# A change to a kernel

A Trainium2 kernel in raw Bass. Each change is traced through the code before it is run; then its result is given, and at the end why.

## The inputs

From the reference program:

~~~python
kernel_name = 'mk_adaln_attn_ffn_d1_seqx_r4_95f5b3'
~~~

The reference program's inputs, by name, type and shape:

~~~text
x: float32 [64, 64, 256]
condB_deltat: float32 [64]
itok_B_0_2: int32 [64]
L0_cond_amplitudes: float32 [64]
L0_cond_frequencies: float32 [64]
L0_attn_W_qkv: float32 [768, 256]
L0_attn_W_o: float32 [256, 256]
L0_attn_log_gamma: float32 [16]
L0_cond2_W1: float32 [256, 64]
L0_cond2_b1: float32 [64]
L0_cond2_v: float32 [64]
L0_ffn_clip_x: float32 [1]
L0_ffn_clip_down: float32 [1]
L0_ffn_w_gate: float32 [704, 256]
L0_ffn_w_up: float32 [704, 256]
L0_ffn_w_down: float32 [256, 704]
~~~

## The kernel

This version passes the check below. Parts that the changes do not touch are left out, as marked.

~~~python
from contextlib import ExitStack
import numpy as np
import concourse.bass as bass
from concourse import mybir
ALU = mybir.AluOpType
ACT = mybir.ActivationFunctionType
AX = mybir.AxisListType
F32 = mybir.dt.float32
BF16 = mybir.dt.bfloat16
I32 = mybir.dt.int32
I8 = mybir.dt.int8
RMAX = bass.bass_isa.ReduceOp.max
P = 128
B, S, D = 64, 64, 256
NH, DK = 16, 16
NA = 64
NI = 704
TOK = B * S
DC = D // P
HC = NH // DC
HW = D // 2
PP = 4
TG = PP * P
G = TOK // TG
NPAIR = TOK // P
IC = -(-NI // P)
LAST = IC - 1
IH = NI - LAST * P
TB = 1024
NB = TOK // TB
U = 2 * LAST + 1
LENT = (3, 7)
OWN = tuple(u for u in range(U) if u not in LENT)
TURN = [2 * i for i in range(LAST)] + [U - 1] + [2 * i + 1 for i in range(LAST)]
T_HALF = LAST + 1
T_LENT = (3, 4, 5)
QMAX = 127.0
LN_EPS = 1e-5
NEG = 1e30
TWO_PI = 2.0 * np.pi
# ... lines 41 to 43 left out
ROUND = 1.5 * 2.0**23
RSQRT_SEED = float(0x5F3759DF)
NEWTON = 3
def build(nc, x, deltat, kinds, amp, freq, w_qkv, w_o, log_gamma, w1, b1, v, clip_x, clip_down, w_gate, w_up, w_down, out):
    x_g = x.rearrange("b s d -> (b s) d").rearrange("(g p q) d -> g q p d", p=PP, q=P)
    out_c = out.rearrange("b s d -> (b s) d").rearrange("(n k q) d -> n q k d", k=2, q=P)
    x1_dram = nc.dram_tensor("x1_dram", [TOK, D], F32).ap()
    x1_g = x1_dram.rearrange("(g p q) d -> g q p d", p=PP, q=P)
    x1_c = x1_dram.rearrange("(n k q) d -> n q k d", k=2, q=P)
    with ExitStack() as ctx:
        def sb(name, shape, dt=F32):
            return ctx.enter_context(nc.sbuf_tensor(name, shape, dt))
        def sem(name):
            return ctx.enter_context(nc.semaphore(name))
        bank = [ctx.enter_context(nc.psum_tensor(f"bank{i}", [P, 512], F32)) for i in range(8)]
        arena = sb("arena", [P, NB * U * 512])
        at = [0]
        def carve(n):
            at[0] += n
            return arena[:, at[0] - n:at[0]]
        qblk = carve(DC * HC * TG).rearrange("p (c h t) -> p c h t", c=DC, h=HC)
        vpad = carve(PP * 2 * 512).rearrange("p (n b k) -> p n b k", n=PP, b=2)
        dec = carve(4 * 512).rearrange("p (i k) -> p i k", i=4)
        kT = carve(DC * TG).rearrange("p (c t) -> p c t", c=DC)
        ksq = carve(DC * TG).rearrange("p (c k) -> p c k", c=DC)
        xT = carve(DC * TG).rearrange("p (c t) -> p c t", c=DC)
        xrot = carve(PP * D).rearrange("p (n d) -> p n d", n=PP)
        x1T = carve(DC * TG).rearrange("p (c t) -> p c t", c=DC)
        yT = carve(2 * D).rearrange("p (r k) -> p r k", r=2)
        pT = carve(TG)
        tanhT = carve(TG)
        pblk = carve(PP * P).rearrange("p (n j) -> p n j", n=PP)
        rot = carve(2 * PP * HW).rearrange("p (r n d) -> p r n d", r=2, n=PP)
        hid = arena[:, :].rearrange("p (n k) -> p n k", k=512)
# ... lines 78 to 80 left out
        at_raw = [0]
        def raw(rows, cols, dt=F32):
            n = rows * cols * (1 if dt == I8 else 4) // 4
            at_raw[0] += n
            return pooled[:, at_raw[0] - n:at_raw[0]].bitcast(dt).rearrange("p (r d) -> p r d", r=rows)
# ... lines 86 to 93 left out
        early = xq_mem[:, :].bitcast(F32)
        mask = early[:, 0:NPAIR * S].rearrange("p (n l) -> p n l", n=NPAIR)
        decay = early[:, NPAIR * S:NPAIR * S + NH * S].rearrange("p (h t) -> p h t", h=NH)
        half_n = NPAIR // 2
        mask_t = early[:, 3072:4096].rearrange("p (n l) -> p n l", n=half_n)
        xin = sb("xin", [P, PP, D])
        xres = sb("xres", [P, PP, D])
        x1 = sb("x1", [P, PP, D])
        wT = sb("wT", [P, 3, DC, D])
        woT = sb("woT", [P, DC, D])
        w1_sb = sb("w1_sb", [P, DC, NA])
        b1_col = sb("b1_col", [NA, 1])
        v_col = sb("v_col", [NA, 1])
        v_rep = sb("v_rep", [P, S])
        gT = [sb(f"guT{i}", [P, DC, NI], BF16) for i in range(2)]
        gT5 = [sb(f"guT5{i}", [P, DC, 2, P], BF16) for i in range(2)]
        dT = sb("dT", [P, IC + 1, D], BF16)
        d_row = sb("d_row", [P, D])
        d_diag = sb("d_diag", [P, DC, P])
        ident = sb("ident", [P, P])
# ... lines 114 to 129 left out
        clip_s = sb("clip_s", [P, 3, 2])
        steps = sb("steps", [P, S])
        base = sb("base", [P, 5, S])
        cnt = sb("cnt", [P, NPAIR])
        var = sb("var", [P, DC, PP, HC])
        newton = sb("newton", [P, 3, DC * PP * HC])
        seed = sb("seed", [P, 2, DC * PP * HC], I32)
        rs = sb("rs", [P, PP, NH])
        rs_b = sb("rs_b", [P, 2, PP, NH])
        sm = sb("sm", [P, PP, S])
        ex = sb("ex", [P, PP, S])
        sm_c = sb("sm_c", [P, 4, PP])
        p_max = sb("p_max", [P, DC * G])
        x_sc = sb("x_sc", [P, 8])
        g_amax = sb("g_amax", [P, 2, IC])
        g_inv = sb("g_inv", [P, 2, IC])
        g_sc = sb("g_sc", [P, 2, IC])
        d_amax = sb("d_amax", [P, 3, DC])
        gu_x = sb("gu_x", [P, 2, IC])
        q8 = sb("q8", [P, 2, DC * 512], I8)
        silu = sb("silu", [P, 4, 512])
# ... lines 151 to 153 left out
        up = xin[:, :, :].rearrange("p n d -> p (n d)").rearrange("p (r k) -> p r k", r=2)
        q_a = silu[:, 3, :]
        h_max = sb("h_max", [P, NB, U])
        u_col = sb("u_col", [P, U])
        h_sc = sb("h_sc", [P, 8])
        k_col = sb("k_col", [P, IC])
        h8 = sb("h8", [P, U, 512], I8)
        early_t = h8[:, 0:8, :].rearrange("p u k -> p (u k)").bitcast(F32).rearrange("p (n l) -> p n l", n=half_n)
        ld_qkv, ld_o, ld_lg, ld_trig, ld_amp, ld_small, ld_d = sem("ld_qkv"), sem("ld_o"), sem("ld_lg"), sem("ld_trig"), sem("ld_amp"), sem("ld_small"), sem("ld_d")
        ld_gu = [sem("ld_gate"), sem("ld_up")]
        xin_in, xres_in, x1_out = sem("xin_in"), sem("xres_in"), sem("x1_out")
        pool_c, dve_c, act_c = sem("pool_chain"), sem("dve_chain"), sem("act_chain")
        consts = sem("consts")
        base_ok = sem("base_ok")
        zeros = sem("zeros")
        kinds_f = sem("kinds_f")
        masks_on = sem("masks_on")
        w_tr, w_ok, wk_ok = sem("w_tr"), sem("w_ok"), sem("wk_ok")
        ang_ok, trig_ok, pow_ok = sem("ang_ok"), sem("trig_ok"), sem("pow_ok")
        lg_abs, lg_exp, lg_one, lg_ln, lg_ok = (sem(n) for n in ("lg_abs", "lg_exp", "lg_one", "lg_ln", "lg_ok"))
        dec_arg, dec_exp, dec_ok = sem("dec_arg"), sem("dec_exp"), sem("dec_ok")
        g_sc_ok, d_sc_ok = sem("g_sc_ok"), sem("d_sc_ok")
        rot_c, rot_half, rot_done = sem("rot_chain"), sem("rot_half"), sem("rot_done")
        xT_tr, xT_ok = sem("xT_tr"), sem("xT_ok")
        k_mm, kT_ok, q_mm, qa_ok, q0_ok, q1_ok = (sem(n) for n in ("k_mm", "kT_ok", "q_mm", "qa_ok", "q0_ok", "q1_ok"))
        kn_tr, ksq_ok, v_mm, v_ok = sem("kn_tr"), sem("ksq_ok"), sem("v_mm"), sem("v_ok")
        attn_c, cond_c = sem("attn_chain"), sem("cond_chain")
        s_mm, dec_done, y_mm, yT_ok, o_mm, x1_done = (sem(n) for n in ("s_mm", "dec_done", "y_mm", "yT_ok", "o_mm", "x1_done"))
        x1T_tr, x1T_ok, w1_mm, tanh_ok, sv_mm = (sem(n) for n in ("x1T_tr", "x1T_ok", "w1_mm", "tanh_ok", "sv_mm"))
        s_sub, ex_ok, p_ok, p_tr, pT_ok, pl_mm, pl_cp, pl_ok = (sem(n) for n in ("s_sub", "ex_ok", "p_ok", "p_tr", "pT_ok", "pl_mm", "pl_cp", "pl_ok"))
        gu_int, gu_tr, gu_ok, d_int, d_tr, dT_ok, dg_ok, dr_mm, dr_ok = (
            sem(n) for n in ("gu_int", "gu_tr", "gu_ok", "d_int", "d_tr", "dT_ok", "dg_ok", "dr_mm", "dr_ok"))
        xm_ok, xm_all, xs_ok = sem("xm_ok"), sem("xm_all"), sem("xs_ok")
        q8_ok, xq_ok, xq0_ok, g_mm, u_mm, silu_ok = (sem(n) for n in ("q8_ok", "xq_ok", "xq0_ok", "g_mm", "u_mm", "silu_ok"))
        up_ok, h_ok, hl_ok = sem("up_ok"), sem("h_ok"), sem("hl_ok")
# ... lines 189 to 195 left out
        W_ORDER = [1, 0, 2, 3]
        TRIG, SMALL = 16 * 3, 16 * 6
        S_SEQ = [(0, 0), (1, 0), (0, 1), (1, 1), (2, 0), (2, 1), (3, 0), (3, 1)]
        S_SLOT = [0, 1, 2, 3, 0, 2, 1, 3]
        S_BANK = [7, 6, 4, 5]
        S_LAST = [max(i for i, (q, _) in enumerate(S_SEQ) if q == p) for p in range(PP)]
        def allowed(engine, link, i, scratch):
            m = mask[:, half_n * i:half_n * i + half_n, :]
            def by_kind(k):
                return kind[:, k, half_n * i:half_n * i + half_n].unsqueeze(2).to_broadcast([P, half_n, S])
            def cols(k):
                return base[:, k, :].unsqueeze(1).to_broadcast([P, half_n, S])
            link(engine.tensor_tensor(m, by_kind(0), cols(3), ALU.mult))
            link(engine.tensor_tensor(scratch, by_kind(1), cols(4), ALU.mult))
            link(engine.tensor_tensor(m, m, scratch, ALU.add))
            return engine.tensor_tensor(m, m, cols(2), ALU.add)
        def own(n, u):
            return len(OWN) * n + OWN.index(u) + 1
        def lent(n, u):
            return len(LENT) * n + LENT.index(u) + 1
        def made(engine, n, u):
            if u in OWN:
                engine.wait_ge(h_ok, own(n, u))
            else:
                engine.wait_ge(hl_ok, lent(n, u))
        def before(u):
            return (u - 4, False) if u >= 4 else (max(v for v in range(U) if v % 4 == u), True)
# ... lines 223 to 269 left out
        def _(pool):
            count = [0]
            def link(ins):
                count[0] += 1
                ins.then_inc(pool_c, 1)
                pool.wait_ge(pool_c, count[0])
# ... lines 276 to 297 left out
            def split_q(g):
                pool.wait_ge(qa_ok, g + 1)
                pool.tensor_tensor(qblk[:, 0, 0, :], q_a, hmask[:, 0:1].to_broadcast([P, TG]), ALU.mult).then_inc(q0_ok, 1)
                for h in range(1, HC):
                    pool.tensor_scalar(qblk[:, 0, h, :], q_a, hmask[:, h:h + 1], 1.0, ALU.mult, ALU.mult).then_inc(q0_ok, 1)
            def rotate(g):
# ... lines 304 to 312 left out
                pool.wait_ge(rot_c, 5 * g - 2)
                pool.tensor_tensor(xrot[:, :, 0:HW], rot[:, 0, :, :], rot[:, 1, :, :], ALU.subtract).then_inc(rot_half, 1)
                pool.wait_ge(rot_half, g)
                pool.tensor_tensor(rot[:, 0, :, :], xin[:, :, 0:HW], s, ALU.mult).then_inc(rot_c, 1)
                pool.tensor_tensor(rot[:, 1, :, :], xin[:, :, HW:D], c, ALU.mult).then_inc(rot_c, 1)
                pool.wait_ge(rot_c, 5 * g)
                pool.tensor_tensor(xrot[:, :, HW:D], rot[:, 0, :, :], rot[:, 1, :, :], ALU.add).then_inc(rot_done, 1)
            for b in range(2):
                half = slice(S * b, S * b + S)
# ... lines 322 to 325 left out
                link(pool.affine_select(out=base[half, 2, :], in_=base[half, 2, :], compare_op=ALU.not_equal, fill=0.0, base=0,
                                        pattern=[[1, S]], channel_multiplier=-1))
            pool.tensor_tensor(base[:, 3, :], base[:, 0, :], base[:, 2, :], ALU.subtract).then_inc(base_ok, 1)
            pool.tensor_tensor(base[:, 4, :], base[:, 1, :], base[:, 2, :], ALU.subtract).then_inc(base_ok, 1)
            pool.wait_ge(base_ok, 2)
            pool.wait_ge(dec_exp, 1)
            for b in range(2):
                half = slice(S * b, S * b + S)
                pool.affine_select(out=decay[half, :, :], in_=decay[half, :, :], compare_op=ALU.is_ge, fill=0.0, base=0,
                                   pattern=[[0, NH], [1, S]], channel_multiplier=-1).then_inc(dec_ok, 1)
                pool.wait_ge(dec_ok, b + 1)
            split_q(0)
# ... lines 338 to 345 left out
            with pool.Fori(1, G - 1) as g:
                split_q(g)
                rotate(g + 1)
            split_q(G - 1)
            pool.wait_ge(xm_ok, 1)
            pool.partition_all_reduce(x_sc[:, 1:2], x_sc[:, 0:1], P, RMAX).then_inc(xm_all, 1)
            with pool.Fori(0, NB) as n:
                for r, u in enumerate(LENT):
                    pool.wait_ge(up_ok, lent(n, u))
                    pool.tensor_tensor(hid[:, bass.ds(U * n + u, 1), :], up[:, r, :].unsqueeze(1), silu[:, u % 4, :].unsqueeze(1),
                                       ALU.mult).then_inc(hl_ok, 1)
            pool.wait_ge(hm_ok, 1)
            pool.partition_all_reduce(h_sc[:, 1:2], h_sc[:, 0:1], P, RMAX).then_inc(hm_all, 1)
            def add_up(n, tiles):
                for j in tiles:
                    pool.wait_ge(x1_in_ok[j], 16 * n + 16)
                    pool.wait_ge(sc_ok, 4 * n + j + 1)
                    pool.tensor_tensor(fin[:, j, :, :], fin[:, j, :, :], x1_in[:, j, :, :], ALU.add).then_inc(fin_ok[j], 1)
# ... lines 364 to 367 left out
        def _(act):
# ... lines 369 to 375 left out
            def weights(s, dst):
                act.wait_ge(w_tr, W_ORDER.index(s) + 1)
                act.activation(dst, bank[s][:, :].rearrange("p (c d) -> p c d", c=DC), ACT.Copy).then_inc(w_ok, 1)
            weights(0, wT[:, 0, :, :])
            count = [0]
            def link(ins):
                count[0] += 1
                ins.then_inc(act_c, 1)
                act.wait_ge(act_c, count[0])
            def integers(raw, ints_8, ints, inv, signal):
                for r in range(raw.shape[1]):
                    ins = act.activation(ints_8[:, r, :], raw[:, r, :], ACT.Identity, scale=inv[:, r:r + 1])
                link(ins)
                act.activation(ints, ints_8, ACT.Copy).then_inc(signal, 1)
            def body(g, attn, cond, first=False):
                c = g - 1
                if attn:
                    for k in range(DC):
                        act.wait_ge(xT_tr, DC * g + k + 1)
                        act.activation(xT[:, k, :], bank[k][:, :], ACT.Copy).then_inc(xT_ok, 1)
                if first:
                    weights(2, wT[:, 2, :, :])
# ... lines 398 to 400 left out
                if cond:
                    for k in range(DC):
                        act.wait_ge(x1T_tr, DC * c + k + 1)
                        act.activation(x1T[:, k, :], bank[2 + k][:, :], ACT.Copy).then_inc(x1T_ok, 1)
                if attn:
                    for k in range(DC):
                        act.wait_ge(k_mm, DC * g + k + 1)
                        act.activation(kT[:, k, :], bank[k][:, :], ACT.Copy).then_inc(kT_ok, 1)
                    act.wait_ge(q_mm, DC * g + 1)
                    act.activation(q_a, bank[4][:, :], ACT.Copy).then_inc(qa_ok, 1)
                    for k in range(DC):
                        act.wait_ge(kn_tr, DC * g + k + 1)
                        act.activation(ksq[:, k, :], bank[3 * (k + 1)][:, :], ACT.Square).then_inc(ksq_ok, 1)
                    act.wait_ge(q_mm, DC * g + DC)
                    for h in range(HC // 2):
                        act.activation(qblk[:, 1, h, :], bank[5][:, :], ACT.Identity, scale=hmask[:, h:h + 1]).then_inc(q1_ok, 1)
                if cond:
                    act.wait_ge(w1_mm, c + 1)
                    act.activation(tanhT[0:NA, :], bank[2][0:NA, :], ACT.Tanh, bias=b1_col[:, 0:1]).then_inc(tanh_ok, 1)
                if attn:
                    for h in range(HC // 2, HC):
# ... lines 422 to 425 left out
                def y_copy(p):
                    act.wait_ge(y_mm, PP * g + p + 1)
                    act.activation(yT[:, p % 2, :], bank[3 if p % 2 == 0 else 0][:, 0:D], ACT.Copy).then_inc(yT_ok, 1)
                if first:
                    act.wait_ge(ld_small, SMALL)
# ... lines 431 to 435 left out
                if cond:
                    act.wait_ge(p_tr, c + 1)
                    act.activation(pT, bank[2][:, :], ACT.Copy).then_inc(pT_ok, 1)
                if first:
                    act.wait_ge(g_sc_ok, 2)
# ... lines 441 to 445 left out
                if cond:
                    for k in range(DC):
                        act.wait_ge(pl_mm, DC * c + k + 1)
                        act.activation(pooledT[:, k, bass.ds(TG * c, TG)], bank[2 - k][:, :], ACT.Copy).then_inc(pl_cp, 1)
                if attn:
                    y_copy(2)
# ... lines 452 to 470 left out
            def quantize(i, k):
                act.activation(q8[:, k, :].rearrange("p (c t) -> p c t", c=DC), pooledT[:, :, bass.ds(512 * i, 512)],
                               ACT.Identity, scale=x_sc[:, 4:5]).then_inc(q8_ok, 1)
                act.wait_ge(q8_ok, i)
                act.activation(xq[:, :, bass.ds(512 * i, 512)], q8[:, k, :].rearrange("p (c t) -> p c t", c=DC),
                               ACT.Copy).then_inc(xq_ok, 1)
# ... lines 477 to 479 left out
            def gates(n, first, last):
                for u in range(U):
# ... lines 482 to 487 left out
                    if u in LENT:
                        act.wait_ge(u_mm, U * n + u + 1)
                        if not first:
                            act.wait_ge(hl_ok, lent(n - 1, u))
                        act.activation(up[:, LENT.index(u), :], bank[2 * (u % 4) + 1][:, :], ACT.Copy).then_inc(up_ok, 1)
                    if not last and u in (2, 6):
                        k = 0 if u == 2 else 1
# ... lines 495 to 502 left out
            def squeeze(n, first):
                for r, u in enumerate(TURN):
                    if first and r in T_LENT:
                        continue
                    if not first:
                        act.wait_ge(hq_ok, U * n + r + 1 - U)
                    act.activation(h8[:, r, :], hid[:, bass.ds(U * n + u, 1), :], ACT.Identity,
                                   scale=k_col[:, u // 2:u // 2 + 1]).then_inc(h8_ok, 1)
# ... lines 511 to 514 left out
        def _(pe):
# ... lines 516 to 522 left out
                last.then_inc(w_tr, 1)
            pe.wait_ge(ld_o, 16)
            for c in range(DC):
                for r in range(DC):
                    last = pe.transpose(bank[3][:, c * D + r * P:c * D + r * P + P], raw_o[:, r, c * P:c * P + P], ident[:, :])
            last.then_inc(w_tr, 1)
            pe.wait_ge(w_ok, 1)
            def scores(g, i):
                p, c = S_SEQ[i]
                if i == 0:
                    pe.wait_ge(q0_ok, HC * g + HC)
                elif i == 1:
                    pe.wait_ge(ksq_ok, DC * g + DC)
                elif i == 2:
                    pe.wait_ge(q1_ok, HC * g + HC)
                elif i >= 4:
                    pe.wait_ge(dec_done, 2 * PP * g + i - 3)
                for b in range(2):
                    t = p * P + b * S
                    last = pe.matmul(bank[S_BANK[i % 4]][S * b:S * b + S, :], kT[:, c, t:t + S], qblk[:, c, :, t:t + S],
                                     start=True, stop=True)
                last.then_inc(s_mm, 1)
            def values(g, p):
                pe.wait_ge(v_ok, 2 * PP * g + 2 * p + 2)
                pe.wait_ge(dec_done, 2 * PP * g + S_LAST[p] + 1)
                if p >= 2:
                    pe.wait_ge(yT_ok, PP * g + p - 1)
# ... lines 550 to 560 left out
                last.then_inc(y_mm, 1)
            def project(g, p, cond):
                pe.wait_ge(yT_ok, PP * g + p + 1)
                if p == 0:
# ... lines 565 to 574 left out
            def pool_rows(c, k):
                o = bank[2 - k]
                for p in range(PP):
                    last = pe.matmul(o[:, p * P:p * P + P], x1[:, p, k * P:k * P + P], pT[:, p * P:p * P + P], start=True, stop=True)
                last.then_inc(pl_mm, 1)
            def body(g, attn, cond, first):
                c = g - 1
                if attn:
                    pe.wait_ge(rot_done, g + 1)
                    for k in range(DC):
                        if first and k == 1:
                            pe.wait_ge(wk_ok, 1)
                        if not first and k == 0:
                            pe.wait_ge(yT_ok, PP * g)
# ... lines 589 to 594 left out
                    pe.wait_ge(x1_done, PP * c + PP)
                    pe.wait_ge(dr_ok, 1)
                    for k in range(DC):
                        for p in range(PP):
                            last = pe.transpose(bank[2 + k][:, p * P:p * P + P], x1[:, p, k * P:k * P + P], ident[:, :])
                        last.then_inc(x1T_tr, 1)
                def q_product(j):
                    for k in range(DC):
                        last = pe.matmul(bank[4 + j][:, :], wT[:, 0, k, j * P:j * P + P], xT[:, k, :], start=(k == 0), stop=(k == DC - 1))
                    last.then_inc(q_mm, 1)
                if attn:
                    pe.wait_ge(wk_ok, 1)
                    pe.wait_ge(xT_ok, DC * g + DC)
                    for j in range(DC):
                        for k in range(DC):
                            last = pe.matmul(bank[j][:, :], wT[:, 1, k, j * P:j * P + P], xT[:, k, :], start=(k == 0), stop=(k == DC - 1))
                        last.then_inc(k_mm, 1)
                    if not first:
                        pe.wait_ge(dec_done, 2 * PP * g)
                        pe.wait_ge(gu_ok, 12)
                    q_product(0)
                    if cond:
                        pe.wait_ge(x1T_ok, DC * c + DC)
                    if first:
                        pe.wait_ge(w_ok, 3)
                    pe.wait_ge(kT_ok, DC * g + DC)
                    for k in range(DC):
                        for p in range(PP):
                            last = pe.transpose(bank[3 * (k + 1)][:, p * P:p * P + P], kT[:, k, p * P:p * P + P], ident[:, :])
                        last.then_inc(kn_tr, 1)
                    q_product(1)
                if cond:
                    pe.wait_ge(x1T_ok, DC * c + DC)
                    for k in range(DC):
                        last = pe.matmul(bank[2][0:NA, :], w1_sb[:, k, :], x1T[:, k, :], start=(k == 0), stop=(k == DC - 1))
                    last.then_inc(w1_mm, 1)
                if attn:
                    for j in range(2):
                        for p in range(2 * j, 2 * j + 2):
                            for k in range(DC):
                                last = pe.matmul(bank[j][:, (p % 2) * D:(p % 2) * D + D], xT[:, k, p * P:p * P + P], wT[:, 2, k, :],
                                                 start=(k == 0), stop=(k == DC - 1))
                        last.then_inc(v_mm, 1)
                if cond:
                    pe.wait_ge(tanh_ok, c + 1)
                    by_batch = tanhT.rearrange("a (p b l) -> a b p l", b=2, l=S)
                    for b in range(2):
                        last = pe.matmul(bank[2][S * b:S * b + S, 0:PP * S], v_rep[:, :], by_batch[:, b, :, :], start=True, stop=True)
                    last.then_inc(sv_mm, 1)
# ... lines 644 to 754 left out
        def _(dve):
            count = [0]
            def link(ins):
                count[0] += 1
                ins.then_inc(dve_c, 1)
                dve.wait_ge(dve_c, count[0])
            dve.memset(pblk, 0.0).then_inc(dve_c, 1)
            dve.memset(tanhT[NA:P, :], 0.0).then_inc(dve_c, 1)
            dve.memset(v_rep[NA:P, :], 0.0).then_inc(dve_c, 1)
            for i in range(2):
                dve.memset(gT5[i][:, :, :, :], 0.0).then_inc(dve_c, 1)
            dve.memset(dT[:, LAST:IC + 1, :], 0.0).then_inc(dve_c, 1)
            count[0] += 6
            dve.wait_ge(ld_lg, 16)
            dve.tensor_scalar(lg[:, 4, :], lg[:, 0, :], -1.0, None, ALU.mult).then_inc(lg_abs, 1)
            dve.wait_ge(lg_abs, 1)
            dve.tensor_tensor(lg[:, 1, :], lg[:, 4, :], lg[:, 0, :], ALU.max).then_inc(lg_abs, 1)
            dve.wait_ge(lg_exp, 1)
            dve.tensor_scalar(lg[:, 2, :], lg[:, 2, :], 1.0, None, ALU.add).then_inc(lg_one, 1)
            dve.wait_ge(ld_trig, TRIG)
            for b in range(2):
# ... lines 776 to 785 left out
            link(dve.tensor_tensor(ang[:, 3, :], ang[:, 3, :], ang[:, 2, :], ALU.min))
            dve.tensor_scalar(ang[:, 3, :], ang[:, 3, :], np.pi / 2, None, ALU.add).then_inc(ang_ok, 1)
            dve.wait_ge(pow_ok, 1)
            dve.wait_ge(trig_ok, 2)
# ... lines 790 to 794 left out
            dve.tensor_tensor(rot[:, 0, :, :], left, cos, ALU.mult)
            dve.tensor_tensor(rot[:, 1, :, :], right, sin, ALU.mult).then_inc(dve_c, 1)
            dve.tensor_tensor(x1[:, :, 0:HW], left, sin, ALU.mult)
            dve.tensor_tensor(x1[:, :, HW:D], right, cos, ALU.mult).then_inc(dve_c, 1)
            count[0] += 2
            dve.wait_ge(dve_c, count[0] - 1)
            dve.tensor_tensor(xrot[:, :, 0:HW], rot[:, 0, :, :], rot[:, 1, :, :], ALU.subtract)
            dve.wait_ge(dve_c, count[0])
            dve.tensor_tensor(xrot[:, :, HW:D], x1[:, :, 0:HW], x1[:, :, HW:D], ALU.add).then_inc(rot_done, 1)
            dve.wait_ge(w_tr, 1)
            link(dve.tensor_copy(wT[:, 1, :, :], bank[1][:, :]))
            heads = wT[:, 1, :, :].rearrange("p c (h d) -> p (c h) d", d=DK)
            mean = newton[:, 0, 0:DC * NH]
            link(dve.tensor_reduce(mean, heads, AX.X, ALU.add))
            link(dve.tensor_scalar(mean, mean, 1.0 / DK, None, ALU.mult))
            dve.tensor_tensor(heads, heads, mean.unsqueeze(2).to_broadcast([P, DC * NH, DK]), ALU.subtract).then_inc(wk_ok, 1)
            dve.wait_ge(consts, 1)
            link(dve.tensor_scalar(steps[:, :], steps[:, :], 0.0, None, ALU.max))
            dve.wait_ge(lg_ln, 1)
            link(dve.tensor_scalar(lg[:, 1, :], lg[:, 0, :], 0.0, None, ALU.min))
            link(dve.tensor_tensor(lg[:, 4, :], lg[:, 1, :], lg[:, 3, :], ALU.subtract))
            dve.tensor_tensor(decay, steps[:, :].unsqueeze(1).to_broadcast([P, NH, S]),
                              lg[:, 4, :].unsqueeze(2).to_broadcast([P, NH, S]), ALU.mult).then_inc(dec_arg, 1)
            def scales(raw, amax, inv, signal):
                link(dve.tensor_reduce(amax, raw, AX.X, ALU.max, apply_absolute_value=True))
                link(dve.tensor_scalar(amax, amax, 1.0 / QMAX, None, ALU.mult))
                dve.reciprocal(inv, amax).then_inc(signal, 1)
            for i in range(2):
                dve.wait_ge(ld_gu[i], 16 * 3)
                scales(raw_gu[i], g_sc[:, i, :], g_inv[:, i, :], g_sc_ok)
            dve.wait_ge(ld_d, 16)
            scales(raw_d, d_amax[:, 0, :], d_amax[:, 1, :], d_sc_ok)
            dve.tensor_scalar(d_diag[:, 0, :], ident[:, :], d_amax[:, 0, 0:1], None, ALU.mult)
            dve.tensor_scalar(d_diag[:, 1, :], ident[:, :], d_amax[:, 0, 1:2], None, ALU.mult).then_inc(dg_ok, 1)
            dve.wait_ge(ld_small, SMALL)
            for b in range(2):
                ins = dve.tensor_copy(kind[S * b:S * b + S, 0, :], kind_i[S * b:S * b + S, :, b])
            link(ins)
            dve.tensor_scalar(kind[:, 1, :], kind[:, 0, :], 1.0, None, ALU.is_equal).then_inc(kinds_f, 1)
            dve.wait_ge(kinds_f, 1)
            dve.tensor_scalar(kind[:, 0, :], kind[:, 0, :], 0.0, None, ALU.is_equal).then_inc(kinds_f, 1)
            dve.tensor_scalar(v_rep[0:NA, :], ones[0:NA, 0:S], v_col[:, 0:1], None, ALU.mult).then_inc(dve_c, 1)
            dve.tensor_copy(identb[:, :], ident[:, :]).then_inc(dve_c, 1)
            count[0] += 2
            dve.wait_ge(zeros, 1)
            def decays(g, lo, hi):
                for i in range(lo, hi):
                    dve.wait_ge(s_mm, 2 * PP * g + i + 1)
                    c = S_SEQ[i][1]
                    dve.tensor_tensor(dec[:, S_SLOT[i], :], bank[S_BANK[i % 4]][:, :], decay[:, c * HC:c * HC + HC, :],
                                      ALU.mult).then_inc(dec_done, 1)
            def residual(g, p, first):
                dve.wait_ge(o_mm, PP * g + p + 1)
                if p == 0:
                    dve.wait_ge(xres_in, 16 * g + 16)
                    if not first:
                        dve.wait_ge(x1_out, 16 * g)
                dve.tensor_tensor(x1[:, p, :], bank[1 + p % 2][:, 0:D], xres[:, p, :], ALU.add).then_inc(x1_done, 1)
            A_LINKS = 2 + 1 + 2 + 3 * NEWTON + 2
            C_LINKS = 5
            def body(g, attn, cond, first):
                c = g - 1
                done = [0, 0]
                def step(ins):
                    done[0] += 1
                    ins.then_inc(attn_c, 1)
                    dve.wait_ge(attn_c, A_LINKS * g + done[0])
                def cstep(ins):
                    done[1] += 1
                    ins.then_inc(cond_c, 1)
                    dve.wait_ge(cond_c, C_LINKS * c + done[1])
                if attn:
                    for k in range(DC):
                        dve.wait_ge(ksq_ok, DC * g + k + 1)
                        step(dve.tensor_reduce(var[:, k, :, :].rearrange("p n h -> p (n h)"),
                                               ksq[:, k, :].rearrange("p (m d) -> p m d", d=DK), AX.X, ALU.add))
                    flat = var[:, :, :, :].rearrange("p c n h -> p (c n h)")
                    ve, y, t = newton[:, 0, :], newton[:, 1, :], newton[:, 2, :]
# ... lines 873 to 882 left out
                    for p in range(PP):
                        dve.wait_ge(v_mm, 2 * g + p // 2 + 1)
                        rows = bank[p // 2][:, (p % 2) * D:(p % 2) * D + D].rearrange("q (n o d) -> q n o d", o=2, d=DK)
                        for b in range(2):
# ... lines 887 to 889 left out
                if cond:
# ... lines 891 to 894 left out
                    dve.tensor_tensor(sm[:, :, :], sm[:, :, :], sm_c[:, 0, :].unsqueeze(2).to_broadcast([P, PP, S]),
                                      ALU.subtract).then_inc(s_sub, 1)
                if attn:
                    decays(g, 0, 3)
# ... lines 899 to 910 left out
                if cond:
                    for k in range(DC):
                        dve.wait_ge(pl_cp, DC * c + k + 1)
                        dve.tensor_reduce(p_max[:, bass.ds(DC * c + k, 1)], pooledT[:, k, bass.ds(TG * c, TG)], AX.X, ALU.max,
                                          apply_absolute_value=True).then_inc(pl_ok, 1)
                if attn:
                    for p in range(1, PP):
# ... lines 918 to 921 left out
            for c in range(DC):
                dve.wait_ge(gu_tr, c + 1)
                o = bank[4 + c][:, :].bitcast(BF16)
                dve.tensor_copy(gT[0][:, c, :], o[:, 0:NI]).then_inc(gu_ok, 1)
                for b in range(2):
                    dve.tensor_copy(gT5[0][:, c, b, IH * b:IH * b + IH], o[:, LAST * P:NI]).then_inc(gu_ok, 1)
            dve.wait_ge(dr_mm, 1)
            dve.tensor_copy(d_row[:, :], bank[2][:, 0:D]).then_inc(dr_ok, 1)
# ... lines 930 to 940 left out
            dve.wait_ge(pl_ok, DC * G)
            dve.tensor_reduce(x_sc[:, 0:1], p_max[:, :], AX.X, ALU.max).then_inc(xm_ok, 1)
            dve.wait_ge(xm_all, 1)
            link(dve.tensor_tensor(x_sc[:, 3:4], x_sc[:, 1:2], clip_s[:, 2, 0:1], ALU.mult))
            link(dve.reciprocal(x_sc[:, 4:5], x_sc[:, 3:4]))
            dve.tensor_scalar(gu_x[:, :, :], g_sc[:, :, :], x_sc[:, 3:4], None, ALU.mult).then_inc(xs_ok, 1)
            half_0 = q8[:, 0, :].rearrange("p (c t) -> p c t", c=DC)
            link(dve.tensor_scalar(half_0, pooledT[:, :, 0:512], x_sc[:, 4:5], None, ALU.mult))
            dve.tensor_copy(xq[:, :, 0:512], half_0).then_inc(xq0_ok, 1)
            dve.tensor_copy(u_col[:, 0:2 * LAST].rearrange("p (i o) -> p i o", o=2),
                            gu_x[:, 1, 0:LAST].unsqueeze(2).to_broadcast([P, LAST, 2]))
            link(dve.tensor_copy(u_col[:, U - 1:U], gu_x[:, 1, LAST:IC]))
            def largest(n, u):
                made(dve, n, u)
                dve.tensor_reduce(h_max[:, bass.ds(n, 1), u:u + 1], hid[:, bass.ds(U * n + u, 1), :], AX.X, ALU.max,
                                  apply_absolute_value=True).then_inc(hm_done, 1)
            LAG = 2
            def hidden(n):
                for u in range(U):
                    if u in OWN:
                        dve.wait_ge(silu_ok, U * n + u + 1)
                        dve.wait_ge(u_mm, U * n + u + 1)
                        dve.tensor_tensor(hid[:, bass.ds(U * n + u, 1), :], bank[2 * (u % 4) + 1][:, :].unsqueeze(1),
                                          silu[:, u % 4, :].unsqueeze(1), ALU.mult).then_inc(h_ok, 1)
                    if u >= LAG:
                        largest(n, u - LAG)
                for u in range(U - LAG, U):
                    largest(n, u)
# ... lines 969 to 975 left out
            link(dve.reciprocal(h_sc[:, 4:5], h_sc[:, 3:4]))
            dve.tensor_scalar(k_col[:, :], gu_x[:, 1, :], h_sc[:, 4:5], None, ALU.mult).then_inc(hs_ok, 1)
            dve.wait_ge(hs_ok, 1)
            for r in T_LENT:
                u = TURN[r]
                dve.tensor_scalar(h8[:, r, :], hid[:, u, :], k_col[:, u // 2:u // 2 + 1], None, ALU.mult).then_inc(h80_ok, 1)
            link(dve.tensor_scalar(d_row[:, :], d_row[:, :], h_sc[:, 3:4], None, ALU.mult))
            def widen(n, lo, hi, first=False):
                for r in range(lo, hi):
                    if first and r in T_LENT:
                        dve.wait_ge(h80_ok, T_LENT.index(r) + 1)
                    else:
                        dve.wait_ge(h8_ok, (r + 1 - sum(q < r for q in T_LENT)) if first else U * n + r + 1 - len(T_LENT))
                    dve.tensor_copy(hid_q[:, bass.ds(U * n + TURN[r], 1), 0:512], h8[:, r, :].unsqueeze(1)).then_inc(hq_ok, 1)
            def scale(n, tiles, first=False, last=False):
                for j in tiles:
                    dve.wait_ge(d_mm, 4 * n + j + 1)
                    if not first:
                        dve.wait_ge(out_ok[j], 16 * n)
                    dve.tensor_tensor(fin[:, j, :, :], bank[j][:, :].rearrange("p (k d) -> p k d", k=2),
                                      d_row[:, :].unsqueeze(1).to_broadcast([P, 2, D]), ALU.mult).then_inc(sc_ok, 1)
                    if last and j % 2:
                        dve.wait_ge(sc_ok, 4 * n + j + 1)
                        dve.wait_ge(x1_in_ok[j], 16 * n + 16)
                        dve.tensor_tensor(fin[:, j, :, :], fin[:, j, :, :], x1_in[:, j, :, :], ALU.add).then_inc(fin_ok[j], 1)
# ... lines 1001 to 1011 left out
_INS = {"x": "x", "deltat": "condB_deltat", "kinds": "itok_B_0_2", "amp": "L0_cond_amplitudes", "freq": "L0_cond_frequencies",
# ... lines 1013 to 1015 left out
def kernel(**inputs):
# ... lines 1017 to 1022 left out
    for arg, name in _INS.items():
        a = _np.ascontiguousarray(inputs[name])
        arrays[f"in_{arg}"] = a
        args[arg] = nc.dram_tensor(f"in_{arg}", a.shape, _mybir.dt.from_np(a.dtype), kind="ExternalInput").ap()
    args["out"] = nc.dram_tensor("out_0", (B, S, D), F32, kind="ExternalOutput").ap()
# ... lines 1028 to 1031 left out
~~~

## The check

Each version is built for the chip and then run in the instruction-level simulator with its race detector on. The run must end, and the outputs must be finite and agree with the reference within bounds. A version can fail by a data race, a semaphore race, a deadlock, NaN or inf, wrong values, a read of memory that it has not written, or a refusal by the build. The simulator fills memory that was never written with NaN and refuses most reads of bytes that still belong to an earlier tile.

## Change 1, to the kernel above

~~~diff
--- before.py
+++ after.py
@@ -6,6 +6,7 @@
 ACT = mybir.ActivationFunctionType
 AX = mybir.AxisListType
 F32 = mybir.dt.float32
+F32R = mybir.dt.float32r
 BF16 = mybir.dt.bfloat16
 I32 = mybir.dt.int32
 I8 = mybir.dt.int8
@@ -66,9 +67,8 @@
         dec = carve(4 * 512).rearrange("p (i k) -> p i k", i=4)
         kT = carve(DC * TG).rearrange("p (c t) -> p c t", c=DC)
         ksq = carve(DC * TG).rearrange("p (c k) -> p c k", c=DC)
-        xT = carve(DC * TG).rearrange("p (c t) -> p c t", c=DC)
+        xres, x1 = (carve(PP * D).rearrange("p (n d) -> p n d", n=PP) for _ in range(2))
         xrot = carve(PP * D).rearrange("p (n d) -> p n d", n=PP)
-        x1T = carve(DC * TG).rearrange("p (c t) -> p c t", c=DC)
         yT = carve(2 * D).rearrange("p (r k) -> p r k", r=2)
         pT = carve(TG)
         tanhT = carve(TG)
@@ -97,11 +97,11 @@
         half_n = NPAIR // 2
         mask_t = early[:, 3072:4096].rearrange("p (n l) -> p n l", n=half_n)
         xin = sb("xin", [P, PP, D])
-        xres = sb("xres", [P, PP, D])
-        x1 = sb("x1", [P, PP, D])
-        wT = sb("wT", [P, 3, DC, D])
+        wT, wT_lo = sb("wT", [P, 3, DC, D], F32R), sb("wT_lo", [P, 3, DC, D], F32R)
         woT = sb("woT", [P, DC, D])
+        xT, xT_lo, x1T, x1T_lo = (sb(n, [P, DC, TG], F32R) for n in ("xT", "xT_lo", "x1T", "x1T_lo"))
         w1_sb = sb("w1_sb", [P, DC, NA])
+        w1_hi, w1_lo = sb("w1_hi", [P, DC, NA], F32R), sb("w1_lo", [P, DC, NA], F32R)
         b1_col = sb("b1_col", [NA, 1])
         v_col = sb("v_col", [NA, 1])
         v_rep = sb("v_rep", [P, S])
@@ -133,15 +133,13 @@
         cnt = sb("cnt", [P, NPAIR])
         var = sb("var", [P, DC, PP, HC])
         newton = sb("newton", [P, 3, DC * PP * HC])
-        seed = sb("seed", [P, 2, DC * PP * HC], I32)
-        rs = sb("rs", [P, PP, NH])
+        seed = sb("seed", [P, 1, DC * PP * HC], I32)
         rs_b = sb("rs_b", [P, 2, PP, NH])
         sm = sb("sm", [P, PP, S])
         ex = sb("ex", [P, PP, S])
         sm_c = sb("sm_c", [P, 4, PP])
         p_max = sb("p_max", [P, DC * G])
         x_sc = sb("x_sc", [P, 8])
-        g_amax = sb("g_amax", [P, 2, IC])
         g_inv = sb("g_inv", [P, 2, IC])
         g_sc = sb("g_sc", [P, 2, IC])
         d_amax = sb("d_amax", [P, 3, DC])
@@ -157,8 +155,8 @@
         u_col = sb("u_col", [P, U])
         h_sc = sb("h_sc", [P, 8])
         k_col = sb("k_col", [P, IC])
-        h8 = sb("h8", [P, U, 512], I8)
-        early_t = h8[:, 0:8, :].rearrange("p u k -> p (u k)").bitcast(F32).rearrange("p (n l) -> p n l", n=half_n)
+        h8 = silu[:, :, :].rearrange("p u k -> p (u k)").bitcast(I8)[:, 0:U * 512].rearrange("p (u k) -> p u k", k=512)
+        early_t = dec[:, 0:2, :].rearrange("p u k -> p (u k)").rearrange("p (n l) -> p n l", n=half_n)
         ld_qkv, ld_o, ld_lg, ld_trig, ld_amp, ld_small, ld_d = sem("ld_qkv"), sem("ld_o"), sem("ld_lg"), sem("ld_trig"), sem("ld_amp"), sem("ld_small"), sem("ld_d")
         ld_gu = [sem("ld_gate"), sem("ld_up")]
         xin_in, xres_in, x1_out = sem("xin_in"), sem("xres_in"), sem("x1_out")
@@ -168,6 +166,7 @@
         zeros = sem("zeros")
         kinds_f = sem("kinds_f")
         masks_on = sem("masks_on")
+        xl_ok, x1l_ok, wl_ok, w1_ok = (sem(n) for n in ("xl_ok", "x1l_ok", "wl_ok", "w1_ok"))
         w_tr, w_ok, wk_ok = sem("w_tr"), sem("w_ok"), sem("wk_ok")
         ang_ok, trig_ok, pow_ok = sem("ang_ok"), sem("trig_ok"), sem("pow_ok")
         lg_abs, lg_exp, lg_one, lg_ln, lg_ok = (sem(n) for n in ("lg_abs", "lg_exp", "lg_one", "lg_ln", "lg_ok"))
@@ -349,6 +348,7 @@
             split_q(G - 1)
             pool.wait_ge(xm_ok, 1)
             pool.partition_all_reduce(x_sc[:, 1:2], x_sc[:, 0:1], P, RMAX).then_inc(xm_all, 1)
+            pool.wait_ge(x1_out, 16 * G)
             with pool.Fori(0, NB) as n:
                 for r, u in enumerate(LENT):
                     pool.wait_ge(up_ok, lent(n, u))
@@ -405,12 +405,12 @@
                 if attn:
                     for k in range(DC):
                         act.wait_ge(k_mm, DC * g + k + 1)
-                        act.activation(kT[:, k, :], bank[k][:, :], ACT.Copy).then_inc(kT_ok, 1)
+                        act.activation(kT[:, k, :], bank[6 + k][:, :], ACT.Copy).then_inc(kT_ok, 1)
                     act.wait_ge(q_mm, DC * g + 1)
                     act.activation(q_a, bank[4][:, :], ACT.Copy).then_inc(qa_ok, 1)
                     for k in range(DC):
                         act.wait_ge(kn_tr, DC * g + k + 1)
-                        act.activation(ksq[:, k, :], bank[3 * (k + 1)][:, :], ACT.Square).then_inc(ksq_ok, 1)
+                        act.activation(ksq[:, k, :], bank[k][:, :], ACT.Square).then_inc(ksq_ok, 1)
                     act.wait_ge(q_mm, DC * g + DC)
                     for h in range(HC // 2):
                         act.activation(qblk[:, 1, h, :], bank[5][:, :], ACT.Identity, scale=hmask[:, h:h + 1]).then_inc(q1_ok, 1)
@@ -526,13 +526,24 @@
                 for r in range(DC):
                     last = pe.transpose(bank[3][:, c * D + r * P:c * D + r * P + P], raw_o[:, r, c * P:c * P + P], ident[:, :])
             last.then_inc(w_tr, 1)
-            pe.wait_ge(w_ok, 1)
+            pe.wait_ge(wl_ok, 1)
+            def parts(o, n, hi, lo, w_hi, w_lo, low_ready, signal, stationary_w):
+                def mm(w, x, k, start=False, stop=False):
+                    return pe.matmul(o, w(k), x(k), start=start, stop=stop) if stationary_w else pe.matmul(o, x(k), w(k), start=start, stop=stop)
+                for k in range(n):
+                    mm(w_hi, hi, k, start=(k == 0))
+                    mm(w_lo, hi, k)
+                low_ready()
+                for k in range(n):
+                    last = mm(w_hi, lo, k, stop=(k == n - 1))
+                if signal is not None:
+                    last.then_inc(signal, 1)
             def scores(g, i):
                 p, c = S_SEQ[i]
                 if i == 0:
                     pe.wait_ge(q0_ok, HC * g + HC)
                 elif i == 1:
-                    pe.wait_ge(ksq_ok, DC * g + DC)
+                    pe.wait_ge(kT_ok, DC * g + DC)
                 elif i == 2:
                     pe.wait_ge(q1_ok, HC * g + HC)
                 elif i >= 4:
@@ -598,43 +609,48 @@
                         for p in range(PP):
                             last = pe.transpose(bank[2 + k][:, p * P:p * P + P], x1[:, p, k * P:k * P + P], ident[:, :])
                         last.then_inc(x1T_tr, 1)
-                def q_product(j):
-                    for k in range(DC):
-                        last = pe.matmul(bank[4 + j][:, :], wT[:, 0, k, j * P:j * P + P], xT[:, k, :], start=(k == 0), stop=(k == DC - 1))
-                    last.then_inc(q_mm, 1)
-                if attn:
-                    pe.wait_ge(wk_ok, 1)
+                def low_x():
+                    pe.wait_ge(xl_ok, DC * g + DC)
+                def project_x(o, s, j, signal):
+                    cols = slice(j * P, j * P + P)
+                    parts(o, DC, lambda k: xT[:, k, :], lambda k: xT_lo[:, k, :], lambda k: wT[:, s, k, cols],
+                          lambda k: wT_lo[:, s, k, cols], low_x, signal, True)
+                if attn:
+                    if first:
+                        pe.wait_ge(wk_ok, 2)
+                    else:
+                        pe.wait_ge(dec_done, 2 * PP * g)
+                        pe.wait_ge(gu_ok, 12)
                     pe.wait_ge(xT_ok, DC * g + DC)
                     for j in range(DC):
-                        for k in range(DC):
-                            last = pe.matmul(bank[j][:, :], wT[:, 1, k, j * P:j * P + P], xT[:, k, :], start=(k == 0), stop=(k == DC - 1))
-                        last.then_inc(k_mm, 1)
-                    if not first:
-                        pe.wait_ge(dec_done, 2 * PP * g)
-                        pe.wait_ge(gu_ok, 12)
-                    q_product(0)
-                    if cond:
-                        pe.wait_ge(x1T_ok, DC * c + DC)
+                        project_x(bank[6 + j][:, :], 1, j, k_mm)
                     if first:
-                        pe.wait_ge(w_ok, 3)
+                        pe.wait_ge(wl_ok, 1)
+                    project_x(bank[4][:, :], 0, 0, q_mm)
                     pe.wait_ge(kT_ok, DC * g + DC)
                     for k in range(DC):
                         for p in range(PP):
-                            last = pe.transpose(bank[3 * (k + 1)][:, p * P:p * P + P], kT[:, k, p * P:p * P + P], ident[:, :])
+                            last = pe.transpose(bank[k][:, p * P:p * P + P], kT[:, k, p * P:p * P + P], ident[:, :])
                         last.then_inc(kn_tr, 1)
-                    q_product(1)
+                    project_x(bank[5][:, :], 0, 1, q_mm)
                 if cond:
                     pe.wait_ge(x1T_ok, DC * c + DC)
-                    for k in range(DC):
-                        last = pe.matmul(bank[2][0:NA, :], w1_sb[:, k, :], x1T[:, k, :], start=(k == 0), stop=(k == DC - 1))
-                    last.then_inc(w1_mm, 1)
-                if attn:
+                    pe.wait_ge(x1l_ok, DC * c + DC)
+                    if not attn or not first:
+                        pe.wait_ge(w1_ok, 1)
+                    parts(bank[2][0:NA, :], DC, lambda k: x1T[:, k, :], lambda k: x1T_lo[:, k, :], lambda k: w1_hi[:, k, :],
+                          lambda k: w1_lo[:, k, :], lambda: None, w1_mm, True)
+                if attn:
+                    if first:
+                        pe.wait_ge(wl_ok, 2)
+                        pe.wait_ge(w_ok, 3)
                     for j in range(2):
+                        pe.wait_ge(ksq_ok, DC * g + j + 1)
                         for p in range(2 * j, 2 * j + 2):
-                            for k in range(DC):
-                                last = pe.matmul(bank[j][:, (p % 2) * D:(p % 2) * D + D], xT[:, k, p * P:p * P + P], wT[:, 2, k, :],
-                                                 start=(k == 0), stop=(k == DC - 1))
-                        last.then_inc(v_mm, 1)
+                            tokens = slice(p * P, p * P + P)
+                            parts(bank[j][:, (p % 2) * D:(p % 2) * D + D], DC, lambda k: xT[:, k, tokens], lambda k: xT_lo[:, k, tokens],
+                                  lambda k: wT[:, 2, k, :], lambda k: wT_lo[:, 2, k, :], lambda: None,
+                                  v_mm if p % 2 else None, False)
                 if cond:
                     pe.wait_ge(tanh_ok, c + 1)
                     by_batch = tanhT.rearrange("a (p b l) -> a b p l", b=2, l=S)
@@ -802,12 +818,21 @@
             dve.wait_ge(dve_c, count[0])
             dve.tensor_tensor(xrot[:, :, HW:D], x1[:, :, 0:HW], x1[:, :, HW:D], ALU.add).then_inc(rot_done, 1)
             dve.wait_ge(w_tr, 1)
-            link(dve.tensor_copy(wT[:, 1, :, :], bank[1][:, :]))
-            heads = wT[:, 1, :, :].rearrange("p c (h d) -> p (c h) d", d=DK)
+            dve.wait_ge(rot_done, 1)
+            centred = x1[:, 0:DC, :]
+            link(dve.tensor_copy(centred, bank[1][:, :].rearrange("p (c d) -> p c d", c=DC)))
+            heads = centred.rearrange("p c (h d) -> p (c h) d", d=DK)
             mean = newton[:, 0, 0:DC * NH]
             link(dve.tensor_reduce(mean, heads, AX.X, ALU.add))
             link(dve.tensor_scalar(mean, mean, 1.0 / DK, None, ALU.mult))
-            dve.tensor_tensor(heads, heads, mean.unsqueeze(2).to_broadcast([P, DC * NH, DK]), ALU.subtract).then_inc(wk_ok, 1)
+            link(dve.tensor_tensor(heads, heads, mean.unsqueeze(2).to_broadcast([P, DC * NH, DK]), ALU.subtract))
+            dve.tensor_copy(wT[:, 1, :, :], centred).then_inc(wk_ok, 1)
+            dve.wait_ge(wk_ok, 1)
+            dve.tensor_tensor(wT_lo[:, 1, :, :], centred, wT[:, 1, :, :].bitcast(F32), ALU.subtract).then_inc(wk_ok, 1)
+            def low_weights(i, s, hi, lo):
+                dve.wait_ge(w_ok, i + 1)
+                dve.tensor_tensor(lo, bank[s][:, :].rearrange("p (c d) -> p c d", c=DC), hi.bitcast(F32), ALU.subtract).then_inc(wl_ok, 1)
+            low_weights(0, 0, wT[:, 0, :, :], wT_lo[:, 0, :, :])
             dve.wait_ge(consts, 1)
             link(dve.tensor_scalar(steps[:, :], steps[:, :], 0.0, None, ALU.max))
             dve.wait_ge(lg_ln, 1)
@@ -815,6 +840,12 @@
             link(dve.tensor_tensor(lg[:, 4, :], lg[:, 1, :], lg[:, 3, :], ALU.subtract))
             dve.tensor_tensor(decay, steps[:, :].unsqueeze(1).to_broadcast([P, NH, S]),
                               lg[:, 4, :].unsqueeze(2).to_broadcast([P, NH, S]), ALU.mult).then_inc(dec_arg, 1)
+            def low_x(g):
+                for k in range(DC):
+                    dve.wait_ge(xT_ok, DC * g + k + 1)
+                    dve.tensor_tensor(xT_lo[:, k, :], bank[k][:, :], xT[:, k, :].bitcast(F32), ALU.subtract).then_inc(xl_ok, 1)
+            low_x(0)
+            low_weights(1, 2, wT[:, 2, :, :], wT_lo[:, 2, :, :])
             def scales(raw, amax, inv, signal):
                 link(dve.tensor_reduce(amax, raw, AX.X, ALU.max, apply_absolute_value=True))
                 link(dve.tensor_scalar(amax, amax, 1.0 / QMAX, None, ALU.mult))
@@ -833,6 +864,10 @@
             dve.tensor_scalar(kind[:, 1, :], kind[:, 0, :], 1.0, None, ALU.is_equal).then_inc(kinds_f, 1)
             dve.wait_ge(kinds_f, 1)
             dve.tensor_scalar(kind[:, 0, :], kind[:, 0, :], 0.0, None, ALU.is_equal).then_inc(kinds_f, 1)
+            dve.tensor_copy(w1_hi[:, :, :], w1_sb[:, :, :]).then_inc(dve_c, 1)
+            count[0] += 1
+            dve.wait_ge(dve_c, count[0])
+            dve.tensor_tensor(w1_lo[:, :, :], w1_sb[:, :, :], w1_hi[:, :, :].bitcast(F32), ALU.subtract).then_inc(w1_ok, 1)
             dve.tensor_scalar(v_rep[0:NA, :], ones[0:NA, 0:S], v_col[:, 0:1], None, ALU.mult).then_inc(dve_c, 1)
             dve.tensor_copy(identb[:, :], ident[:, :]).then_inc(dve_c, 1)
             count[0] += 2
@@ -863,6 +898,12 @@
                     done[1] += 1
                     ins.then_inc(cond_c, 1)
                     dve.wait_ge(cond_c, C_LINKS * c + done[1])
+                if attn and not first:
+                    low_x(g)
+                if cond:
+                    for k in range(DC):
+                        dve.wait_ge(x1T_ok, DC * c + k + 1)
+                        dve.tensor_tensor(x1T_lo[:, k, :], bank[2 + k][:, :], x1T[:, k, :].bitcast(F32), ALU.subtract).then_inc(x1l_ok, 1)
                 if attn:
                     for k in range(DC):
                         dve.wait_ge(ksq_ok, DC * g + k + 1)
@@ -944,6 +985,7 @@
             link(dve.tensor_tensor(x_sc[:, 3:4], x_sc[:, 1:2], clip_s[:, 2, 0:1], ALU.mult))
             link(dve.reciprocal(x_sc[:, 4:5], x_sc[:, 3:4]))
             dve.tensor_scalar(gu_x[:, :, :], g_sc[:, :, :], x_sc[:, 3:4], None, ALU.mult).then_inc(xs_ok, 1)
+            dve.wait_ge(x1_out, 16 * G)
             half_0 = q8[:, 0, :].rearrange("p (c t) -> p c t", c=DC)
             link(dve.tensor_scalar(half_0, pooledT[:, :, 0:512], x_sc[:, 4:5], None, ALU.mult))
             dve.tensor_copy(xq[:, :, 0:512], half_0).then_inc(xq0_ok, 1)
~~~

### Trace

1. The diff in order:
- `F32R` is added.
- The arena loses `xT` and `x1T` and gains `xres` and `x1`.
- `wT`, `xT` and `x1T` become separate F32R buffers with `_lo` partners. `w1_hi` and `w1_lo` are new.
- `seed` shrinks to one row. `rs` and `g_amax` go.
- `h8` becomes a view of `silu`. `early_t` becomes a view of `dec[:, 0:2]`.
- Semaphores `xl_ok`, `x1l_ok`, `wl_ok` and `w1_ok` are new.
- Pool and DVE wait for `x1_out` at `16 * G`.
- ACT reads K from banks 6 and 7, and the K transpose from banks 0 and 1.
- PE gets `parts`, which runs three products per term, and new waits.
- DVE centres the K weights in `x1` and forms every low part.

2. Arena size. HC = 8, so `qblk` takes 8192 words, `vpad` 4096 and `dec` 2048. `kT`, `ksq`, `xres`, `x1` and `xrot` take 1024 each. `yT`, `pT`, `tanhT` and `pblk` take 512 each, and `rot` takes 1024. The sum is 22528. The arena holds NB * U * 512 = 4 * 11 * 512 = 22528, so it fills exactly, as it did with `xT` and `x1T`.

3. SBUF growth. Added: `wT_lo` 6144 bytes, four x buffers 16384, w1 parts 1024. Removed: `xres` and `x1` 8192, `h8` 5632, and about 560 in small items. The net is roughly +9 KiB. The declarations of lines 78-93 and 114-129 are left out, so the total cannot be formed.

4. Start-up, banks 0 and 1. ACT `weights(0, ...)` reads bank 0 and raises `w_ok` to 1. DVE `low_weights(0, 0, ...)` waits for that, reads bank 0 and raises `wl_ok` to 1. PE has `pe.wait_ge(wl_ok, 1)` before any body, so the first x transpose into bank 0 follows both reads. Bank 1 is read only by the linked copy into `centred`, which completes before the first `wk_ok`. PE waits for `wk_ok` 1 at k == 1.

5. Does `centred = x1[:, 0:DC, :]` overwrite rotation scratch still being read? The last reader is the `xrot[:, :, HW:D]` add, which raises `rot_done`. `dve.wait_ge(rot_done, 1)` stands before the copy. Could Pool's `rotate(1)` satisfy that wait instead? Part of `rotate` is left out. PE's bank 1 transposes for g = 0 need `wk_ok` 1, which comes after this wait. The printed lines show no early increment. The centring steps are linked, and `wT_lo` is formed after `wait_ge(wk_ok, 1)`. That is the completion wait which the Trainium skill (VectorE perf modes) requires for a same-engine read after write.

6. Does the early `low_x(0)` on DVE form a cycle? It waits for `xT_ok` 1 and 2 from ACT. ACT needs `xT_tr`, and PE needs `rot_done` 1, `wl_ok` 1 and `wk_ok` 1. DVE has raised all of these by then. `dec_arg` is raised before `low_x(0)` too. `low_weights(1, 2, ...)` needs `w_ok` 2, which ACT's `weights(2, ...)` gives directly after its x copies. PE meanwhile does its hi products and waits for `xl_ok` 2, which DVE has raised. No cycle appears.

7. g = 0 in PE. `wk_ok` 2 covers both K weight parts. K goes to banks 6 and 7. Q0 needs the low part of slot 0 (`wl_ok` 1). `kT_ok` 2 comes before the transposes into banks 0 and 1. Their old readers are the ACT x copies and DVE `low_x`, and PE passed `xl_ok` 2 inside `project_x`. V needs `wl_ok` 2, and bank 0 needs `ksq_ok` 1 while bank 1 needs `ksq_ok` 2. `var` reads SBUF `ksq`, not the bank.

8. The removed wait in `scores`. For i == 1 the bank is 6. It used to hold the K transpose read by Square, and now it holds K read by the kT copy, so `kT_ok` fits. For i == 0 the bank is 7, and PE passed `kT_ok` before the transposes. i == 2 uses bank 4, whose reader `q_a` precedes `q0_ok`. i == 3 uses bank 5, covered by `q1_ok` at i == 2.

9. Middle trip, g = 3, c = 2. The K product waits for `dec_done` 24, so every score bank has been read, and for `gu_ok` 12. DVE runs `low_x(3)`, waiting for `xT_ok` 7 and 8, then reads banks 2 and 3 after `x1T_ok` 5 and 6. ACT's read of each bank is complete at those values, so the two engines do not collide there. PE writes bank 2 for w1 after `x1T_ok` 6 and `x1l_ok` 6. The wait for `w1_ok` 1 is emitted because `first` is false. Bank 3 is next written by y, later in PE's order.

10. WAR on the new buffers. `xT_lo` for g + 1 is written after `xT_ok` of g + 1. That follows PE transposes issued after the V products of g, and the Trainium skill (TensorE) has matmuls start and complete in program order. ACT rewrites `xT` after PE has passed `xl_ok` of g, so DVE's read is over. `x1T` and `x1T_lo` are guarded the same way by `x1l_ok`.

11. Last trip, cond only (c = 7). x1T transposes, ACT copies, DVE low parts, then w1 after `x1l_ok` 16. `low_x` is skipped because `attn` is false. The counts agree.

12. Operands. Each F32R buffer is written as F32R by an ACT or DVE instruction, and DVE reads the high parts back through `bitcast(F32)`. Each subtract has at most one PSUM tensor input, which is legal. The products xh·wh + xh·wl + xl·wh omit only the low-by-low term. In `parts` only k == 0 has start. V's second half of a bank starts after the first half's group is complete, so the cleared bits cost nothing.

13. `x1` occupies words 17408-18431 of the arena, which are hid rows 34 and 35. The last x1 store may be in flight when hidden values are written. Pool and DVE are the only writers of `hid`, and both wait for `x1_out` 128 = 16 * 8. PE's reads of `x1` ended before `pl_ok` 16. The last `xres` load was consumed by `residual`.

14. `h8` needs 11 * 512 = 5632 bytes and `silu` has 8192. The first h8 writes follow `hs_ok`. That follows the global maximum, hence every `made`, hence every silu read. The definition of `fin` is left out, so a shared view there cannot be checked.

15. `early_t` on `dec[:, 0:2]` has 1024 words for 16 * 64, so it fits. Which engine calls `allowed` with it is left out. DVE use after the first body would be safe, since `residual` waits for every `o_mm`. Pool use beside `decays(0, ...)` would race. No printed line decides it. The readers of `seed`'s second row, if any, are left out too.

16. Weighing. Every printed bank handover, count and WAR closes. The riskiest printed access is the hidden write over `x1`, closed by `wait_ge(x1_out, 16 * G)` on both writers. The unseen risk is `early_t` on `dec`, which would be a data race. The forecast is a pass.

Verdict before the run: it passes the check (chance of passing: 69 in 100).

### Result

The version passed the check.

## Why change 1 passed

A near version failed with a data race:

~~~text
RaceCondition: Single-core race (core 0)
WRITE(arena) without proper synchronization with prior op READ(arena) that updates x1_out to 128, but this WRITE only waited on x1_out >= 112. The prior op is SDMA packets on HWDGE queue of SP (qSPDynamicHW) engines 0,1,2,3,4,5,6,7,8,9,10,11,12,13,14,15 (#44 on engine 0).
Prior Instruction I-100 :  SP DMACopy wait:S[x1_done]>=32 out=[dt.float32@x1_dram_set+917504:[[256, 128], [32768, 4], [1, 256]]] in=[dt.float32@arena_set+17408:[[22528, 128], [256, 4], [1, 256]]] queue=qSPDynamicHW mode=Copy oob_is_err=True cce_op=AluOpType.bypass single_packet=False ant_dge_precooked=True  update:S[x1_out]+=16
[cut]
~~~

From that version to this one:

~~~diff
--- before.py
+++ after.py
@@ -349,4 +349,5 @@
             pool.wait_ge(xm_ok, 1)
             pool.partition_all_reduce(x_sc[:, 1:2], x_sc[:, 0:1], P, RMAX).then_inc(xm_all, 1)
+            pool.wait_ge(x1_out, 16 * G)
             with pool.Fori(0, NB) as n:
                 for r, u in enumerate(LENT):
@@ -985,4 +986,5 @@
             link(dve.reciprocal(x_sc[:, 4:5], x_sc[:, 3:4]))
             dve.tensor_scalar(gu_x[:, :, :], g_sc[:, :, :], x_sc[:, 3:4], None, ALU.mult).then_inc(xs_ok, 1)
+            dve.wait_ge(x1_out, 16 * G)
             half_0 = q8[:, 0, :].rearrange("p (c t) -> p c t", c=DC)
             link(dve.tensor_scalar(half_0, pooledT[:, :, 0:512], x_sc[:, 4:5], None, ALU.mult))
~~~

The change carves `x1` out of the arena, which later holds `hid`. By the carve order `x1` starts at word 8192 + 4096 + 2048 + 3 * 1024 = 17408 and takes 1024 words, so it covers `hid` rows 34 and 35. With U = 11 these are n = 3, u = 1 and 2, both in `OWN`, which DVE writes in `hidden`. The store of the last `x1` group may still be reading those bytes.

In the passing version `dve.wait_ge(x1_out, 16 * G)` holds DVE until `x1_out` is 128 before any hidden value. The near version lacks it and the Pool wait. Its message names a read at `arena_set+17408`, the SP store I-100 to DRAM offset 917504 = 7 * 512 * 256, the last group, which brings `x1_out` to 128. The write had waited only for 112, which is 16 * 7 from `residual` at g = 7. The write is therefore likely DVE's; the cut message does not name it.

The rule comes from the message: an engine's write over bytes that a DMA reads must be ordered after that DMA's completion, and a wait for the count that this DMA completes gives that order. The DMA page of the Trainium skill agrees that the ordering available is the full completion count. Pool's `LENT` rows at n = 3 are 36 and 40, outside `x1`. The Pool wait alone or the DVE wait alone: not run.

The trace in hindsight. The forecast was right. Step 13 decided it: words 17408-18431, rows 34 and 35, and the count 128 = 16 * 8 all recount, and the near version's message prints the same offset. Step 13 did not say which engine writes those two rows; it is DVE. Step 2's total of 22528 words and step 3's growth of about 9 KiB also recount. The pass settles for the simulator step 3's open SBUF total, step 14's doubt about `fin`, and step 15's doubts about `early_t` on `dec` and the second row of `seed`; those rested on left-out lines. It does not settle the doubts about `fin` and `early_t` for the chip. Step 5 also rested on a partly left-out `rotate`.

To carry over. When a buffer that a DMA stores from is moved into an arena reused by a later phase, compute which later rows cover its words and check that their writer waits for the last store's full count, not the previous group's.
